# A change to a kernel

A Trainium2 kernel in raw Bass. Each change is traced through the code before it is run; then its result is given, and at the end why.

## The inputs

From the reference program:

~~~python
kernel_name = 'mk_early_fusion_d4_tok_img1024_r4_55c6be'
~~~

The reference program's inputs, by name, type and shape:

~~~text
x: float32 [32, 3, 96, 96]
txt: float32 [32, 32, 256]
L0_tok_W: float32 [256, 768]
L0_tok_b: float32 [256]
L0_attn_W_z: float32 [256, 256]
L0_attn_W_params: float32 [96, 256]
L0_attn_conv_w: float32 [256, 1, 4]
L0_attn_W_dt: float32 [256, 64]
L0_attn_b_dt: float32 [256]
L0_attn_A_log: float32 [256, 16]
L0_attn_D: float32 [256]
L0_attn_W_out: float32 [256, 256]
L0_ffn_Wg: float32 [256, 8]
L0_ffn_bg: float32 [8]
L0_ffn_W1: float32 [8, 256, 1024]
L0_ffn_W2: float32 [8, 1024, 256]
L0_ffn_W3: float32 [8, 256, 1024]
L1_attn_norm_w: float32 [256]
L1_attn_in_w: float32 [256, 512]
L1_attn_in_b: float32 [512]
L1_attn_conv_w: float32 [4, 256]
L1_attn_conv_b: float32 [256]
L1_attn_param_w: float32 [256, 768]
L1_attn_param_b: float32 [768]
L1_attn_skip: float32 [256]
L1_attn_out_w: float32 [256, 256]
L1_attn_out_b: float32 [256]
L1_ffn_fc1_A: float32 [64, 256, 64]
L1_ffn_fc1_B: float32 [64, 64, 1024]
L1_ffn_fc2_A: float32 [64, 1024, 64]
L1_ffn_fc2_B: float32 [64, 64, 256]
L1_ffn_fc1_logits: float32 [64]
L1_ffn_fc2_logits: float32 [64]
L2_attn_Wq: float32 [256, 256]
L2_attn_Wk: float32 [256, 256]
L2_attn_Wv: float32 [256, 256]
L2_attn_Wo: float32 [256, 256]
L2_ffn_Wg: float32 [256, 8]
L2_ffn_bg: float32 [8]
L2_ffn_We: float32 [8, 256, 256]
L2_ffn_be: float32 [8, 256]
L3_attn_Wq: float32 [256, 256]
L3_attn_Wk: float32 [64, 256]
L3_attn_Wv: float32 [64, 256]
L3_attn_Wo: float32 [256, 256]
L3_ffn_tile_sigs: float32 [8, 256]
L3_ffn_W: float32 [8, 256, 256]
L3_ffn_b: float32 [8, 256]
~~~

## The kernel

This version passes the check below. Parts that the changes do not touch are left out, as marked.

~~~python
from contextlib import ExitStack
import numpy as np
import concourse.bass as bass
from concourse import mybir
ALU = mybir.AluOpType
ACT = mybir.ActivationFunctionType
F32 = mybir.dt.float32
I32 = mybir.dt.int32
AX_X = mybir.AxisListType.X
P = 128
D = 256
HALVES = D // P
BATCH = 32
N_IMG = 36
N_TXT = 32
SEQ = N_IMG + N_TXT
TOKENS = BATCH * SEQ
TILES = TOKENS // P
CHUNK_BATCHES = [7, 7, 6, 6, 6]
# ... lines 20 to 22 left out
DUOS = (TILES + 1) // 2
DUO_END = [min(2 * P * (d + 1), TOKENS) for d in range(DUOS)]
DUO_TILES = [range(2 * d, min(2 * d + 2, TILES)) for d in range(DUOS)]
DUOS_OF = [[d for d in range(DUOS) if (CHUNK_END[c - 1] if c else 0) < DUO_END[d] <= CHUNK_END[c]] for c in range(CHUNKS)]
DUOS_IN = [-(-CHUNK_END[c] // (2 * P)) for c in range(CHUNKS)]
GROUPS = [(0, 4), (4, 8), (8, 12), (12, 16), (16, 17)]
NX = 6
# ... lines 30 to 34 left out
CONV = 4
EXPERTS = 8
HIDDEN = 1024
HT = HIDDEN // P
PRIMS = 64
RANK = 64
TOP_PRIMS = 32
PAIRS = TOP_PRIMS * RANK // P
PSLOTS = 6
PHALF = HIDDEN // 2
PASSES = 4
# ... lines 46 to 50 left out
GROUP = 4
HEAD = 16
HPAD = 32
SLOTS = 2
PIECES = 3
PROWS = 91
# ... lines 57 to 64 stand in the diff
L0A, L0F, L1A, L1F, L2A, L2F, L3A, L3F = range(8)
class Banks:
    def __init__(self, tensor, banks, tenants):
        self.tensor, self.banks, self.tenants = tensor, banks, tenants
        self.bank, self.before, self.planned = {}, {}, 0
    def plan(self, key, freed_by):
        bank = self.banks[self.planned % len(self.banks)]
        self.planned += 1
        self.bank[key], self.before[key] = bank, self.tenants.get(bank)
        self.tenants[bank] = freed_by
    def at(self, key):
        return self.tensor[:, self.bank[key], :]
    def wait_free(self, engine, key):
        if self.before[key]:
# ... lines 79 to 87 stand in the diff
        sems = {}
        def sem(name):
            if name not in sems:
                sems[name] = ctx.enter_context(nc.semaphore(name))
            return sems[name]
        h = sb("h", [P, TILES, D])
# ... lines 94 to 101 left out
        ones = sb("ones", [P, P])
# ... lines 103 to 142 left out
        be3 = sb("be3", [EXPERTS, D])
        wq3 = part(0, 4 * D, k=HALVES * GROUP).rearrange("p (k j) n -> p k j n", k=HALVES)
# ... lines 145 to 151 stand in the diff
        gate = sb("gate", [P, 6, TILES, EXPERTS])
        gcol = sb("gcol", [P, 8, TILES])
# ... lines 154 to 162 left out
        before = sb("before", [P, P])
        jrow = sb("jrow", [1, BLOCKS])
# ... lines 165 to 169 left out
        w2c = w_late[:, HALVES * HIDDEN:].rearrange("p (k n) -> p k n", k=HT)
        w_last = w_late[:].rearrange("p (e k n) -> p e k n", e=EXPERTS, k=HALVES)
        WORK = 25100
        work = sb("work", [P, WORK])
# ... lines 174 to 205 left out
        at0 = [0]
        def take(n):
            at0[0] += n
            assert at0[0] <= WORK
            return work[:, at0[0] - n:at0[0]]
# ... lines 211 to 223 stand in the diff
        gs = full()
        xr = full()
        up = carve(2 * HALVES * NMAX).rearrange("p (r m n) -> p r m n", r=2, m=HALVES)
# ... lines 227 to 261 left out
        h_ready = sem("h_ready")
# ... lines 263 to 266 left out
        A = Banks(psum, [0, 1, 2, 3, 4, 5], tenants)
# ... lines 268 to 272 left out
        CP = Banks(psum, [4, 5], tenants)
        pe_order = []
        def step(*what):
            pe_order.append(what)
# ... lines 277 to 285 left out
                        B.plan(("logits", router), (sem("logits_used"), router + 1))
# ... lines 287 to 292 left out
        def plan_h(key, block, c, ring=A):
# ... lines 294 to 298 left out
                W8.plan(("gateT", r, j), (sem("gateT_kept"), (r - 1) * CHUNKS + j + 1))
# ... lines 300 to 338 left out
        for k in range(CHUNKS * N_STATE):
# ... lines 340 to 346 left out
            if n == 2:
                for m in range(HALVES):
                    CW.plan(("w2c", c, m), (sem("cw_used"), 2 * c + m + 1))
                step("w2c", c)
            if k in UNIT_K:
                plan_units(1)
# ... lines 353 to 361 stand in the diff
            if j + 1 < BLOCKS:
                A.plan(("xT", j + 1), (sem("xT_kept"), j + 2))
                step("xT", j + 1)
            if j < BLOCKS:
# ... lines 366 to 369 left out
            if j:
                B.plan(("ey", j - 1), (sem("y_kept"), j))
# ... lines 372 to 475 left out
        def _(sp):
            def load(dst, name, signal):
                sp.dma_start(dst, t[name]).then_inc(sem(signal), 16)
# ... lines 479 to 481 left out
            for f, name in enumerate(("fc1_logits", "fc2_logits")):
                sp.dma_start(prow[:, f, :], t[name + "_row"].to_broadcast([PRIMS, PRIMS])).then_inc(
                    sem("prim_loaded"), 16)
                sp.dma_start(pcol[:, f, 0:1], t[name + "_col"]).then_inc(sem("prim_loaded"), 16)
            load(wtok, "wtok", "tok_loaded")
            load(tokb[:], "tokb", "tok_loaded")
            first_img = CHUNK_BATCHES[0] * N_IMG
# ... lines 489 to 501 stand in the diff
            for dst, name in ((bg0, "bg0"), (bg2, "bg2"), (first, "first")):
                sp.dma_start(dst[:], t[name].to_broadcast([P, EXPERTS])).then_inc(sem("gate_loaded"), 16)
            load(vec1[:], "vec1", "rest_loaded")
            load(ob1[:], "ob1", "rest_loaded")
            def load_unit(i):
                p, kt = divmod(i, PAIRS)
                f = p // 2
                if i >= PSLOTS:
                    sp.wait_ge(sem("tile_used"), i - PSLOTS + 1)
                for w in range(2):
# ... lines 512 to 514 left out
                    for dst, name in ((tile_long[i % PSLOTS], ("B1", "A2")[f] + f"_{p % 2}"),
                                      (tile_short[i % PSLOTS], ("A1", "B2")[f])):
                        sp.dma_start(dst[rows, :], t[name][bass.DynSlice(prim, 1)].rearrange("e p n -> (e p) n")).then_inc(
                            sem(f"slot{i % PSLOTS}"), 16)
            def load_c(k):
                c, n = divmod(k, N_STATE)
                if k >= CRING:
                    sp.wait_ge(sem("y_part"), 2 * (k - CRING) + 2)
                sp.dma_start(cbr[:, k % CRING, 0:ntok(c)], c_rows[n:n + 1, chunk(c)].to_broadcast([P, ntok(c)])).then_inc(
                    sem(f"c_loaded{k % CRING}"), 16)
            sp.wait_ge(sem("prim_w_kept"), 2)
            for i in range(EARLY):
                load_unit(i)
            sp.wait_ge(sem("par_kept"), CHUNKS)
            sp.dma_start(c_rows, pc[DT_RANK:DT_RANK + N_STATE, :]).then_inc(sem("c_stored"), 16)
            sp.wait_ge(sem("c_stored"), 16)
            sp.wait_ge(sem("u0_done"), 2 * CHUNKS)
            done = EARLY
            for k in range(CHUNKS * N_STATE):
                load_c(k)
                while done < PASSES * PAIRS and (done < EARLY + 2 or k + 2 in UNIT_K and UNIT_K[k + 2] + EARLY == done):
                    load_unit(done)
                    done += 1
            sp.wait_ge(sem("tile_used"), PASSES * PAIRS)
            for dst, name in ((win1, "win1"), (wp1, "wp1"), (wout1, "wout1"), (wq2, "wq2"), (wk2, "wk2"), (wv2, "wv2"),
# ... lines 540 to 550 stand in the diff
                return e, new
# ... lines 552 to 586 stand in the diff
            wait_all(sp, L2A)
            load(w_last, "we2", "we2_loaded")
            wait_all(sp, L3A)
            load(w_last, "we3", "we3_loaded")
            for d in range(DUOS):
                wait_h(sp, L3F + 1, d)
                i = DUO_TILES[d]
                sp.dma_start(out.rearrange("(i p) n -> p i n", p=P)[:, i[0]:i[-1] + 1, :], h[:, i[0]:i[-1] + 1, :]).then_inc(
                    sem("stored"), 16)
            sp.wait_ge(sem("stored"), 16 * DUOS)
        @block.tensor
        def _(pe):
            def product(dst, lhs, rhs, parts):
                for k in range(parts):
                    mm = pe.matmul(dst, lhs(k), rhs(k), start=(k == 0), stop=(k == parts - 1))
                return mm
            def ln(b, d):
                dst = ln_ring.get(b, A).wait_free(pe, ("ln", b, d))
                for i in DUO_TILES[d]:
                    pe.wait_ge(sem("nx"), TILES * b + i + 1)
                    src = xtok[:, 0, i] if b == L0F else nxr[:, i % NX]
                    for k in range(HALVES):
                        at = (i % 2) * D + k * P
                        tr = pe.transpose(dst[:, at:at + P], src[:, k * P:(k + 1) * P], ident[:])
# ... lines 611 to 617 stand in the diff
                        pe.wait_ge(sem("tok_kept"), 2 * c + 2)
                for i in DUO_TILES[d]:
# ... lines 620 to 623 left out
            def into_h(key, w, lhs, c, parts=HALVES, ring=A, bias=None):
                for d in DUOS_OF[c]:
                    dst = ring.wait_free(pe, (key, d))
                    for i in DUO_TILES[d]:
                        cols = dst[:, (i % 2) * D:(i % 2 + 1) * D]
                        for k in range(parts):
                            mm = pe.matmul(cols, lhs(k, slice(i * P, (i + 1) * P)), w[:, k, :], start=(k == 0),
                                           stop=(k == parts - 1 and bias is None))
                        if bias is not None:
                            mm = pe.matmul(cols, ones[0:1, :], bias, start=False, stop=True)
                    mm.then_inc(sem("to_h"), 1)
# ... lines 635 to 688 left out
            def w2c_(c):
# ... lines 690 to 692 left out
                for m in range(HALVES):
                    dst = CW.wait_free(pe, ("w2c", c, m))
                    pe.matmul(dst[:, 0:ntok(c)], a_t[lo:hi, 3, m * P:(m + 1) * P], pc[lo:hi, chunk(c)], start=True,
                              stop=True).then_inc(sem("cw_done"), 1)
            def out0(c):
                pe.wait_ge(sem("y_gated"), 2 * c + 2)
                into_h("out0", wout0, lambda k, cols: zs[:, k, cols], c, ring=CW)
# ... lines 700 to 706 stand in the diff
                dst = B.wait_free(pe, ("logits", r)) if d == 0 else B.at(("logits", r))
                for i in DUO_TILES[d]:
                    mm = product(dst[:, i * EXPERTS:(i + 1) * EXPERTS], lambda k: xn[:, k, i * P:(i + 1) * P],
                                 lambda k: w[:, k, :], HALVES)
                if d == DUOS - 1:
                    mm.then_inc(sem("logits_done"), 1)
            def gateT(r):
                pe.wait_ge(sem("gates"), r)
                for j in range(CHUNKS):
                    dst = W8.wait_free(pe, ("gateT", r, j))
                    for i in range(4 * j, min(4 * j + 4, TILES)):
                        tr = pe.transpose(dst[0:EXPERTS, (i - 4 * j) * P:(i - 4 * j + 1) * P], gate[:, 5, i, :], ident[:])
                    tr.then_inc(sem("gateT_done"), 1)
            def rank():
# ... lines 721 to 738 stand in the diff
                tr.then_inc(sem("xT_done"), 1)
            def e13(j):
                pe.wait_ge(sem(f"w13_loaded{j % 2}"), 32 * (j // 2 + 1))
                pe.wait_ge(sem("xT_kept"), j + 1)
                for q in range(2):
                    for w, (key, done) in enumerate((("e1", "e1_done"), ("e3", "e3_done"))):
                        dst = A.wait_free(pe, (key, j, q))
                        for i in range(4):
                            col = (4 * q + i) * P
                            mm = product(dst[:, i * P:(i + 1) * P], lambda k: w13[:, j % 2, w, k, col:col + P],
                                         lambda k: xT[:, j % 2, k, :], HALVES)
                        mm.then_inc(sem(done), 1)
            def ey(j):
                pe.wait_ge(sem("hidden"), 2 * (j + 1))
                pe.wait_ge(sem(f"w2_loaded{j % 2}"), 16 * (j // 2 + 1))
                dst = B.wait_free(pe, ("ey", j))
# ... lines 755 to 896 left out
            def pv3(b):
# ... lines 898 to 901 left out
                for g in range(KV_HEADS):
                    mm = pe.matmul(dst[g * HPAD:(g + 1) * HPAD, 0:GROUP * SEQ], vb3[0:SEQ, at3(b), g * HPAD:(g + 1) * HPAD],
                                   pT3[0:SEQ, g, :], start=True, stop=True, tile_position=(0, g * HPAD))
                mm.then_inc(sem("o3_done"), 1)
            def out3(c):
# ... lines 907 to 913 stand in the diff
            for name, *args in pe_order:
                steps[name](*args)
        @block.scalar
        def _(act):
            count = [0]
            def link(ins):
                count[0] += 1
                ins.then_inc(sem("act_chain"), 1)
                act.wait_ge(sem("act_chain"), count[0])
            def ln(b, ds=range(DUOS)):
                for d in ds:
                    n = len(DUO_TILES[d])
                    act.wait_ge(sem("tr_done"), DUOS * b + d + 1)
                    src = ln_ring.get(b, A).at(("ln", b, d))[:, 0:n * D].rearrange("p (t k n) -> p k t n", k=HALVES, n=P)
                    if b == L1A:
                        for k in range(HALVES):
                            ins = act.activation(xr[:, k, duo(d)].rearrange("p (t n) -> p t n", n=P), src[:, k], ACT.Copy,
                                                 scale=nw1[:, k:k + 1])
                    else:
                        ins = act.activation(xn[:, :, duo(d)].rearrange("p k (t n) -> p k t n", n=P), src, ACT.Copy)
# ... lines 934 to 936 left out
            def router_act(r):
                if r == 0:
                    act.wait_ge(sem("top_shift"), 1)
                    act.activation(gcol[:, 3], gcol[:, 2], ACT.Exp).then_inc(sem("top_exp"), 1)
                    return
                if r == 1:
                    act.wait_ge(sem("router_shift"), 1)
                    act.activation(gate[:, 0], gate[:, 0], ACT.Exp).then_inc(sem("router_exp"), 1)
# ... lines 945 to 954 left out
            for c in range(CHUNKS):
                nb = CHUNK_BATCHES[c]
                for m in range(HALVES):
                    act.wait_ge(sem("tok_done"), 2 * c + m + 1)
# ... lines 959 to 966 stand in the diff
                for m in range(HALVES):
# ... lines 968 to 974 left out
            def keep_comp(p):
                act.wait_ge(sem("tile_used"), (p + 1) * PAIRS)
                for j in range(2):
                    src = CP.at(("comp", p, j))
# ... lines 979 to 1000 left out
            for k in range(CHUNKS * N_STATE):
# ... lines 1002 to 1005 left out
                if k + 1 in UNIT_K:
                    i = UNIT_K[k + 1] + EARLY
                    act.wait_ge(sem(f"slot{i % PSLOTS}"), 64 * (i // PSLOTS + 1))
                    j = (i // PAIRS // 2) * PAIRS + i % PAIRS
                    act.activation(tile_short[i % PSLOTS], tile_short[i % PSLOTS], ACT.Copy,
                                   scale=wexp[:, j:j + 1]).then_inc(sem("late_scaled"), 1)
                for m in range(HALVES):
# ... lines 1013 to 1016 left out
                    act.activation(dst[:, :, 1:SEQ + 1], seqs(dtx[:, m, chunk(c)]), ACT.Exp,
# ... lines 1018 to 1029 stand in the diff
                    act.wait_ge(sem("e3_done"), 2 * (j - 1))
                copy(xT[:, j % 2], A.at(("xT", j))[:, 0:D].rearrange("p (k n) -> p k n", k=HALVES), "xT_kept")
            def keep_y(j):
                act.wait_ge(sem("ey_done"), j + 1)
# ... lines 1034 to 1041 stand in the diff
                    i = 2 * j + q
                    act.wait_ge(sem("e1_done"), i + 1)
# ... lines 1044 to 1050 left out
            for c in range(CHUNKS):
                for j in range(4):
                    src = A.at(("in1", c, j))[:, 0:ntok(c)]
                    act.wait_ge(sem("in1_done"), 4 * c + j + 1)
                    if j < 2:
                        if c >= 2:
                            act.wait_ge(sem("conv1"), 2 * (c - 2) + j + 1)
                        act.activation(up[:, c % 2, j, 0:ntok(c)], src, ACT.Identity, bias=inb1[:, j:j + 1]).then_inc(
# ... lines 1059 to 1099 left out
                    act.wait_ge(sem("o2_done"), 2 * c + m + 1)
                    copy(oT[:, m, chunk(c)], A.at(("o2", c, m))[:, 0:ntok(c)], "o2_kept")
# ... lines 1102 to 1108 stand in the diff
                    act.wait_ge(sem("s3_done"), PIECES * CHUNK_B0[c - 1])
                    act.wait_ge(sem("o3_done"), CHUNK_B0[c - 1])
                src = A.at(("k3", c))
                for g in range(KV_HEADS):
                    rows = slice(g * HPAD, (g + 1) * HPAD)
                    ins = act.activation(kblk[rows, at3(CHUNK_B0[c]):at3(CHUNK_B0[c]) + CHUNK_BATCHES[c], g, :],
                                         seqs(src[rows, 0:ntok(c)]), ACT.Copy)
                ins.then_inc(sem("k3_kept"), 1)
# ... lines 1117 to 1165 left out
        def _(dve):
            count = [0]
            def link(ins):
                count[0] += 1
                ins.then_inc(sem("dve_chain"), 1)
                dve.wait_ge(sem("dve_chain"), count[0])
# ... lines 1172 to 1191 left out
            def norm(b, g):
# ... lines 1193 to 1200 left out
                        dve.wait_ge(sem("tr_done"), DUOS * b + max(0, i // 2 - NX // 2 + 1))
                    r = rs[:, 1 if b == L1A else 0, i:i + 1]
                    dve.tensor_scalar(xtok[:, 0, i] if b == L0F else nxr[:, i % NX], h[:, i], mv[:, i, 0:1], r, ALU.subtract,
                                      ALU.mult).then_inc(sem("nx"), 1)
                if b in (L0F, L1A):
                    for i in range(t0, t1):
                        ins = dve.tensor_scalar(h[:, i], h[:, i], kept[:, 0, i:i + 1], kept[:, 1, i:i + 1], ALU.mult, ALU.add)
# ... lines 1208 to 1218 left out
            def conv(dst, src, taps, bias, signal):
# ... lines 1220 to 1224 left out
                for k in range(1, CONV):
                    ins = dve.scalar_tensor_tensor(d[:, :, k:SEQ], s[:, :, 0:SEQ - k], taps[:, CONV - 1 - k:CONV - k],
# ... lines 1227 to 1229 left out
                ins.then_inc(sem(signal), 1)
            def top1(src, dst, tmp, col):
                bc = lambda a: a.unsqueeze(2).to_broadcast([P, TILES, EXPERTS])
                link(dve.tensor_reduce(gcol[:, col], src, AX_X, ALU.max))
                link(dve.tensor_tensor(tmp, src, bc(gcol[:, col]), ALU.is_equal))
                link(dve.tensor_tensor(tmp, tmp, first[:].unsqueeze(1).to_broadcast([P, TILES, EXPERTS]), ALU.mult))
                link(dve.tensor_reduce(gcol[:, 7], tmp, AX_X, ALU.max))
                link(dve.tensor_tensor(dst, tmp, bc(gcol[:, 7]), ALU.is_equal))
# ... lines 1238 to 1258 stand in the diff
                link(dve.tensor_scalar(bexp[:, 0], bexp[:, 0], float(EXPERTS - 1), None, ALU.min))
# ... lines 1260 to 1271 stand in the diff
                    ins = dve.tensor_tensor(x, src, bias, ALU.add)
                else:
                    ins = dve.tensor_copy(x, src)
                ins.then_inc(sem("logits_used"), 1)
                dve.wait_ge(sem("logits_used"), r + 1)
                if r == 1:
                    link(dve.tensor_reduce(gcol[:, 2], x, AX_X, ALU.max))
                    dve.tensor_tensor(x, x, bc(gcol[:, 2]), ALU.subtract).then_inc(sem("router_shift"), 1)
# ... lines 1280 to 1298 left out
                        sem("chosen_weights"), 1)
# ... lines 1300 to 1434 left out
                    dve.scalar_tensor_tensor(ytmp[:, m, 0:ntok(c)], CW.at(("w2c", c, m))[:, 0:ntok(c)], skip0[:, m:m + 1],
                                             u0[:, m, chunk(c)], ALU.subtract, ALU.mult).then_inc(sem("cw_used"), 1)
# ... lines 1437 to 1470 left out
            before = to_h[0], count[0]
# ... lines 1472 to 1479 left out
            for j in range(BLOCKS):
                if j >= 2:
                    dve.wait_ge(sem("ey_done"), j - 1)
                for q in range(2):
                    i = 2 * j + q
                    dve.wait_ge(sem("e1_silu"), i + 1)
# ... lines 1486 to 1503 stand in the diff
                    dve.wait_ge(sem("in1_u"), 2 * c + m + 1)
                    if c >= 2:
# ... lines 1506 to 1562 left out
            def sum3(b):
                dve.wait_ge(sem("s3_exp"), b + 1)
                v = p3[0:PROWS, b % (AHEAD + 1)].rearrange("p i g s -> p (i g) s")
                total, inv = st3[0:PROWS, b % (AHEAD + 1), 1, :], st3[0:PROWS, b % (AHEAD + 1), 2, :]
                link(dve.tensor_reduce(total, v, AX_X, ALU.add))
                dve.reciprocal(inv, total).then_inc(sem("s3_sum"), 1)
# ... lines 1569 to 1579 left out
            router(2)
# ... lines 1581 to 1595 stand in the diff
            hv = hf.rearrange("p m (b t) -> p m b t", t=SEQ)
            for m in range(HALVES):
                ins = pool.tensor_copy(hv[:, m, :, N_IMG:SEQ], txt[:, m])
            ins.then_inc(sem("pool_setup"), 1)
            def ln(b, groups=range(len(GROUPS))):
                for g in groups:
                    t0, t1 = GROUPS[g]
                    v = rs[:, 0:2 if b == L1A else 1, t0:t1]
                    pool.wait_ge(sem("var_ready"), len(GROUPS) * b + g + 1)
                    pool.tensor_tensor(v, v, power[:].unsqueeze(2).to_broadcast(
                        [P, 2 if b == L1A else 1, t1 - t0]), ALU.pow).then_inc(sem("rstd_ready"), 1)
            ln(L0A)
            pool.wait_ge(sem("prim_w_kept"), 2)
            def scale_units(i0, i1):
                for i in range(i0, i1):
                    pool.wait_ge(sem(f"slot{i % PSLOTS}"), 64 * (i // PSLOTS + 1))
# ... lines 1612 to 1618 left out
            for m in range(HALVES):
                for n in range(N_STATE):
                    ins = pool.tensor_scalar(diag[:, m, n, :], ident[:], w_f[:, m, n:n + 1], None, ALU.mult)
            ins.then_inc(sem("diag_ready"), 1)
            scale_units(PAIRS, EARLY)
            for c in range(CHUNKS):
                for m in range(HALVES):
# ... lines 1626 to 1631 left out
                    pool.tensor_tensor(d[:, :, 2:SEQ + 1], u[:, :, 1:SEQ], u[:, :, 0:SEQ - 1], ALU.subtract).then_inc(
                        sem("steps_ready"), 1)
            for k in range(CHUNKS * N_STATE):
                c = k // N_STATE
                pool.wait_ge(sem(f"c_loaded{k % CRING}"), 16 * (k // CRING + 1))
                for m in range(HALVES):
# ... lines 1638 to 1640 left out
                        pool.wait_ge(sem("y_added"), g - RING + 1)
                    f = f_buf[:, g % RING, 0:CHUNK_BATCHES[c] * (SEQ + 1)].rearrange("p (b t) -> p b t", t=SEQ + 1)
# ... lines 1643 to 1664 stand in the diff
            pool.memset(kblk, 0.0).then_inc(sem("pool_setup"), 1)
            ln(L3A)
            for b in range(BATCH):
                pool.wait_ge(sem("s3_sum"), b + 1)
                v = p3[0:PROWS, b % (AHEAD + 1)].rearrange("p i g s -> p (i g) s")
                pool.tensor_tensor(v, v, st3[0:PROWS, b % (AHEAD + 1), 2, :].unsqueeze(2).to_broadcast(
# ... lines 1671 to 1683 left out
def layouts(i):
# ... lines 1685 to 1696 left out
    return {
        "xp": rows(patch), "wtok": rows(i["L0_tok_W"].T), "tokb": halves(i["L0_tok_b"]),
        "txt": halves(i["txt"].transpose(2, 0, 1)),
        "wz": rows(i["L0_attn_W_z"].T), "wpar": rows(wpar), "wdt": i["L0_attn_W_dt"].T,
        "wout0": rows(i["L0_attn_W_out"].T), "conv0": halves(i["L0_attn_conv_w"][:, 0]),
        "dtb": halves(i["L0_attn_b_dt"]), "alog": halves(i["L0_attn_A_log"]), "alogT": i["L0_attn_A_log"].T,
        "skip0": halves(i["L0_attn_D"]),
# ... lines 1704 to 1709 stand in the diff
        "fc2_logits_row": i["L1_ffn_fc2_logits"][None], "fc2_logits_col": i["L1_ffn_fc2_logits"][:, None],
        "wg0": rows(i["L0_ffn_Wg"]), "wg2": rows(i["L2_ffn_Wg"]), "sig3": rows(i["L3_ffn_tile_sigs"].T),
        "be2": i["L2_ffn_be"], "be3": i["L3_ffn_b"], "bg0": i["L0_ffn_bg"][None], "bg2": i["L2_ffn_bg"][None],
        "first": (EXPERTS - np.arange(EXPERTS)).astype(f32)[None],
        "ob1": i["L1_attn_out_b"][None], "win1": rows(i["L1_attn_in_w"]), "wp1": rows(i["L1_attn_param_w"]), "wout1": rows(i["L1_attn_out_w"]),
        "vec1": np.concatenate([v.reshape(P, -1) for v in vec], 1),
# ... lines 1716 to 1740 left out
    got = run_bass_kernel_spmd(nc, [arrays], core_ids=[0]).results[0]["out"]
    return np.ascontiguousarray(got.reshape(BATCH, SEQ, D))
~~~

## The check

Each version is built for the chip and then run in the instruction-level simulator with its race detector on. The run must end, and the outputs must be finite and agree with the reference within bounds. A version can fail by a data race, a semaphore race, a deadlock, NaN or inf, wrong values, a read of memory that it has not written, or a refusal by the build. The simulator fills memory that was never written with NaN and refuses most reads of bytes that still belong to an earlier tile.

## Change 1, to the kernel above

~~~diff
--- before.py
+++ after.py
@@ -57,8 +57,7 @@
 PIECE0 = [0, 91, 181]
 AHEAD = 3
 BLOCKS = SLOTS * TOKENS // P + EXPERTS - 1
-XR = 6
-TILES_IN = [64 * len(range(r, PASSES * PAIRS, PSLOTS)) for r in range(XR)]
+XR = 4
 EPS_LN = 1e-5
 EPS_RMS = 1e-6
 NEG = -1e30
@@ -79,9 +78,9 @@
             engine.wait_ge(*self.before[key])
         return self.at(key)
 def build(nc, t, out):
-    x_slots = nc.dram_tensor("x_slots", (BLOCKS * P, D), F32, kind="Internal").ap()
+    x_rows = nc.dram_tensor("x_rows", (TOKENS, D), F32, kind="Internal").ap()
     c_rows = nc.dram_tensor("c_rows", (N_STATE, TOKENS), F32, kind="Internal").ap()
-    y_slots = nc.dram_tensor("y_slots", (BLOCKS * P, D), F32, kind="Internal").ap()
+    y_rows = nc.dram_tensor("y_rows", (SLOTS * TOKENS + P, D), F32, kind="Internal").ap()
     with ExitStack() as ctx:
         def sb(name, shape, dt=F32):
             return ctx.enter_context(nc.sbuf_tensor(name, shape, dt))
@@ -145,7 +144,12 @@
         wk3 = part(4 * D, D, k=HALVES)
         wv3 = part(5 * D, D, k=HALVES)
         wo3 = part(6 * D, 4 * D, k=GROUP)
-        pos = sb("pos", [P, SLOTS, TILES], I32)
+        place = sb("place", [P, 2, SLOTS, TILES])
+        place_i = sb("place_i", [P, SLOTS, TILES], I32)
+        slot_of = sb("slot_of", [P, 3, BLOCKS])
+        row_of = sb("row_of", [P, 2, BLOCKS], I32)
+        tab = sb("tab", [P, SLOTS * TILES + 1 + P])
+        row_id, spare, count_up = tab[:, 0:SLOTS * TILES], tab[:, SLOTS * TILES:SLOTS * TILES + 1], tab[:, SLOTS * TILES + 1:]
         blk = sb("blk", [1, 2, BLOCKS], I32)
         ecol = sb("ecol", [P, 6, EXPERTS])
         ecol_i = sb("ecol_i", [P, EXPERTS], I32)
@@ -211,13 +215,14 @@
         w13 = take(2 * 2 * HALVES * HIDDEN).rearrange("p (r w k n) -> p r w k n", r=2, w=2, k=HALVES)
         w2 = take(2 * HT * D).rearrange("p (r k n) -> p r k n", r=2, k=HT)
         xtok = take(SLOTS * TILES * D).rearrange("p (s i n) -> p s i n", s=SLOTS, i=TILES)
+        onehot = xtok[:, 1].rearrange("p i n -> p (i n)").rearrange("p (s i q) -> p s i q", s=SLOTS, i=TILES)
+        in_block = work[:, at0[0]:at0[0] + SLOTS * TILES * 2 * BLOCKS].rearrange("p (i a j) -> p i a j", a=2, j=BLOCKS)
         xblk = take(XR * D).rearrange("p (r n) -> p r n", r=XR)
         xT = take(2 * D).rearrange("p (r k n) -> p r k n", r=2, k=HALVES)
         sq_flat = sq[:].rearrange("p r m n -> p (r m n)")
         sa = sq_flat[:, 0:2 * 4 * P].rearrange("p (r n) -> p r n", r=2)
         hm = take(2 * HIDDEN).rearrange("p (r k n) -> p r k n", r=2, k=HT)
         yblk = sq_flat[:, 8 * P:8 * P + 2 * D].rearrange("p (r n) -> p r n", r=2)
-        zeros = work[:, 24000:24000 + D]
         limit[0] = WORK - TOKENS
         cursor[0] = 0
         u1 = full()
@@ -353,9 +358,11 @@
             if n == N_STATE - 1:
                 plan_h("out0", L0A, c, CW)
         plan_ln(L0F, range(DUOS), 0)
-        A.plan(("rank",), (sem("rank_used"), 1))
-        A.plan(("count",), (sem("count_used"), 1))
+        A.plan(("rank",), (sem("placed"), 1))
+        A.plan(("count",), (sem("count_used"), 2))
         step("rank")
+        A.plan(("inv",), (sem("slots_known"), 3))
+        step("inv")
         A.plan(("xT", 0), (sem("xT_kept"), 1))
         step("xT", 0)
         for j in range(BLOCKS + 1):
@@ -489,13 +496,10 @@
             sp.dma_start(xp[:, :, 0:first_img], t["xp"][:, :, 0:first_img]).then_inc(sem("tok_loaded"), 16)
             sp.dma_start(xp[:, :, first_img:], t["xp"][:, :, first_img:]).then_inc(sem("xp_loaded"), 16)
             load(txt, "txt", "txt_loaded")
-            sp.wait_ge(sem("pool_setup"), 1)
-            sp.dma_start(x_slots.rearrange("(j p) d -> p j d", p=P),
-                         zeros.unsqueeze(1).to_broadcast([P, BLOCKS, D])).then_inc(sem("slots_cleared"), 16)
             for dst, name in ((wz, "wz"), (wpar, "wpar"), (wdt, "wdt"), (wout0, "wout0"), (conv0, "conv0"),
                               (dtb, "dtb"), (skip0, "skip0")):
                 load(dst[:], name, "l0_loaded")
-            for dst, name in ((before, "before"), (jrow, "jrow")):
+            for dst, name in ((before, "before"), (jrow, "jrow"), (tab, "tab")):
                 load(dst[:], name, "gate_loaded")
             for dst, name in ((wg0, "wg0"), (wg2, "wg2"), (sig3, "sig3"), (be2, "be2"), (be3, "be3")):
                 load(dst[:], name, "gate_loaded")
@@ -540,11 +544,6 @@
                               (wo2, "wo2")):
                 load(dst, name, "rest_loaded")
             wait_all(sp, L0F)
-            sp.wait_ge(sem("blocks_known"), 1)
-            def load_rows(j):
-                if j >= XR:
-                    sp.wait_ge(sem("xT_done"), j - XR + 1)
-                sp.dma_start(xblk[:, j % XR], x_slots[j * P:(j + 1) * P, :]).then_inc(sem(f"slot{j % XR}"), 16)
             def expert_of(j):
                 e = sp.value_load(blk[0:1, 0, j:j + 1], min_val=0, max_val=EXPERTS - 1)
                 new = sp.value_load(blk[0:1, 1, j:j + 1], min_val=0, max_val=1) > 0 if j >= 2 else None
@@ -552,35 +551,36 @@
             def load_w13(j):
                 if j >= 2:
                     sp.wait_ge(sem("e3_done"), 2 * (j - 1))
-                e, new = expert_of(j)
+                e, new = expert_of(j) if j else (0, None)
                 for dst, name in ((w13[:, j % 2, 0], "W1"), (w13[:, j % 2, 1], "W3")):
                     src = t[name][bass.DynSlice(e, 1)].rearrange("e p k n -> (e p) k n")
                     sp.dma_start(dst, src, cond=new).then_inc(sem(f"w13_loaded{j % 2}"), 16)
             def load_w2(j):
                 if j >= 2:
                     sp.wait_ge(sem("ey_done"), j - 1)
-                e, new = expert_of(j)
+                e, new = expert_of(j) if j else (0, None)
                 src = t["W2"][bass.DynSlice(e, 1)].rearrange("e p k n -> (e p) k n")
                 sp.dma_start(w2[:, j % 2], src, cond=new).then_inc(sem(f"w2_loaded{j % 2}"), 16)
-            def store_block(j):
-                sp.wait_ge(sem("y_kept"), j + 1)
-                sp.dma_start(y_slots[j * P:(j + 1) * P, :], yblk[:, j % 2]).then_inc(sem(f"y_stored{j % 2}"), 16)
-            for j in range(2):
-                load_w13(j)
-                load_w2(j)
-            sp.wait_ge(sem("scattered"), 16 * SLOTS * TILES)
-            for j in range(XR):
-                load_rows(j)
+            load_w13(0)
+            load_w2(0)
+            for t0, t1 in GROUPS:
+                sp.wait_ge(sem("nx"), TILES * L0F + t1)
+                sp.dma_start(x_rows.rearrange("(i p) d -> p i d", p=P)[:, t0:t1, :], xtok[:, 0, t0:t1, :]).then_inc(
+                    sem("x_stored"), 16)
+            sp.wait_ge(sem("blocks_known"), 1)
+            load_w13(1)
+            load_w2(1)
             for j in range(BLOCKS):
                 if j + 2 < BLOCKS:
                     load_w13(j + 2)
                 if 2 <= j + 1 < BLOCKS:
                     load_w2(j + 1)
-                if j:
-                    store_block(j - 1)
-                if j + XR < BLOCKS:
-                    load_rows(j + XR)
-            store_block(BLOCKS - 1)
+            for r in range(2):
+                sp.wait_ge(sem(f"y_stored{r}"), 16 * ((BLOCKS + 1 - r) // 2))
+            for g, (t0, t1) in enumerate(GROUPS):
+                for k in range(SLOTS):
+                    sp.dma_start(xtok[:, k, t0:t1, :], y_rows[k * TOKENS:(k + 1) * TOKENS].rearrange(
+                        "(i p) d -> p i d", p=P)[:, t0:t1, :]).then_inc(sem(f"gathered{g}"), 16)
             wait_all(sp, L1F)
             for dst, name in ((wq3, "wq3"), (wk3, "wk3"), (wv3, "wv3"), (wo3, "wo3")):
                 load(dst, name, "attn3_loaded")
@@ -611,7 +611,7 @@
                 tr.then_inc(sem("tr_done"), 1)
             def hT(d):
                 if d == 0:
-                    pe.wait_ge(sem("pool_setup"), 6)
+                    pe.wait_ge(sem("pool_setup"), 5)
                 dst = F.wait_free(pe, ("hT", d))
                 for c in range(CHUNKS):
                     if d in DUOS_OF[c]:
@@ -700,7 +700,7 @@
             def logits(r, d):
                 b = router_block[r]
                 if r == 0 and d == 0:
-                    pe.wait_ge(sem("gate_loaded"), 10 * 16)
+                    pe.wait_ge(sem("gate_loaded"), 11 * 16)
                     pe.wait_ge(sem("act_setup"), 3)
                 pe.wait_ge(sem("normed"), DUOS * b + d + 1)
                 w = (wg0[:], wg2[:], sgn3[:, 0])[r]
@@ -721,18 +721,21 @@
                 pe.wait_ge(sem("chosen"), 1)
                 pe.wait_ge(sem("prim_loaded"), 10 * 16)
                 dst = A.wait_free(pe, ("rank",))
-                pe.matmul(dst[:, 0:TILES * EXPERTS], before[:], gate[:, 4], start=True, stop=False)
-                for i in range(TILES - 1):
-                    n = TILES - 1 - i
-                    pe.matmul(dst[:, (i + 1) * EXPERTS:TILES * EXPERTS].rearrange("p (i e) -> p i e", e=EXPERTS),
-                              ones[:], gate[:, 4, i, :].unsqueeze(1).to_broadcast([P, n, EXPERTS]), start=False,
-                              stop=(i == TILES - 2))
+                pe.matmul(dst[:, 0:TILES * EXPERTS], before[:], gate[:, 4], start=True, stop=True)
                 dst = A.wait_free(pe, ("count",))
-                for i in range(TILES):
-                    mm = pe.matmul(dst[:, 0:EXPERTS], ones[:], gate[:, 4, i, :], start=(i == 0), stop=(i == TILES - 1))
-                mm.then_inc(sem("ranked"), 1)
+                pe.matmul(dst[:, 0:TILES * EXPERTS], ones[:], gate[:, 4], start=True, stop=True).then_inc(sem("ranked"), 1)
+            def inv():
+                pe.wait_ge(sem("weights_placed"), 1)
+                dst = A.wait_free(pe, ("inv",))
+                for k in range(SLOTS):
+                    pe.wait_ge(sem("placed"), k + 2)
+                    for i in range(TILES):
+                        g = k * TILES + i
+                        mm = pe.matmul(dst[:, 0:2 * BLOCKS], onehot[:, k, i, :], in_block[:, g].rearrange("p a j -> p (a j)"),
+                                       start=(g == 0), stop=(g == SLOTS * TILES - 1))
+                mm.then_inc(sem("inverted"), 1)
             def xT_(j):
-                pe.wait_ge(sem(f"slot{j % XR}"), TILES_IN[j % XR] + 16 * (j // XR + 1))
+                pe.wait_ge(sem("x_scaled"), j + 1)
                 dst = A.wait_free(pe, ("xT", j))
                 for m in range(HALVES):
                     tr = pe.transpose(dst[:, m * P:(m + 1) * P], xblk[:, j % XR, m * P:(m + 1) * P], ident[:])
@@ -907,7 +910,7 @@
                 pe.wait_ge(sem("o3_kept"), CHUNK_B0[c] + CHUNK_BATCHES[c])
                 into_h("out3", wo3, lambda k, cols: oT3[:, k, cols], c, GROUP)
             steps = {"ln": ln, "hT": hT, "tok": tok, "prims": prims, "guards": guards, "z": z, "dt": dt, "yacc": yacc,
-                     "w2c": w2c_, "out0": out0, "logits": logits, "gateT": gateT, "dbias": dbias, "rank": rank, "xT": xT_, "e13": e13, "ey": ey,
+                     "w2c": w2c_, "out0": out0, "logits": logits, "gateT": gateT, "dbias": dbias, "rank": rank, "inv": inv, "xT": xT_, "e13": e13, "ey": ey,
                      "in1": in1, "par1": par1, "out1": out1, "comp": comp, "f1": f1, "f2": f2, "qkv2": qkv2,
                      "s2": s2, "pT2": pT2, "o2": o2, "out2": out2, "dense": dense, "kv3": kv3, "q3": q3_,
                      "s3": s3, "pT3": pT3_, "pv3": pv3, "out3": out3}
@@ -959,8 +962,8 @@
                     act.activation(seqs(hf[:, m, chunk(c)])[:, :, 0:N_IMG],
                                    F.at(("tok", c, m))[:, 0:nb * N_IMG].rearrange("p (b t) -> p b t", t=N_IMG),
                                    ACT.Identity, bias=tokb[:, m:m + 1]).then_inc(sem("tok_kept"), 1)
-            act.wait_ge(sem("gate_loaded"), 10 * 16)
-            act.wait_ge(sem("pool_setup"), 5)
+            act.wait_ge(sem("gate_loaded"), 11 * 16)
+            act.wait_ge(sem("pool_setup"), 4)
             act.activation(sgn3[:, 0], sig3[:], ACT.Sign).then_inc(sem("act_setup"), 1)
             ln(L0A)
             for c in range(CHUNKS):
@@ -1018,12 +1021,12 @@
                                    scale=a_neg[:, m, n:n + 1]).then_inc(sem("decay"), 1)
             ln(L0F)
             router_act(0)
-            act.wait_ge(sem("chosen_weights"), 1)
-            for i in range(TILES):
-                act.wait_ge(sem("tr_done"), DUOS * L0F + i // 2 + 1)
-                for k in (1, 0):
-                    act.activation(xtok[:, k, i], xtok[:, 0, i], ACT.Copy,
-                                   scale=gcol[:, 5 + k, i:i + 1]).then_inc(sem("xtok_kept"), 1)
+            def scale_x(j):
+                if j == 0:
+                    act.wait_ge(sem("slots_known"), 3)
+                act.wait_ge(sem(f"row{j % XR}"), 16 * (j // XR + 1))
+                act.activation(xblk[:, j % XR], xblk[:, j % XR], ACT.Copy, scale=slot_of[:, 2, j:j + 1]).then_inc(
+                    sem("x_scaled"), 1)
             def keep_xT(j):
                 act.wait_ge(sem("xT_done"), j + 1)
                 if j >= 2:
@@ -1034,8 +1037,12 @@
                 if j >= 2:
                     act.wait_ge(sem(f"y_stored{j % 2}"), 16 * (j // 2))
                 copy(yblk[:, j % 2], B.at(("ey", j))[:, 0:D], "y_kept")
+            scale_x(0)
+            scale_x(1)
             keep_xT(0)
             for j in range(BLOCKS):
+                if j + 2 < BLOCKS:
+                    scale_x(j + 2)
                 if j + 1 < BLOCKS:
                     keep_xT(j + 1)
                 for q in range(2):
@@ -1102,7 +1109,7 @@
             ln(L2F)
             router_act(1)
             ln(L3A)
-            act.wait_ge(sem("pool_setup"), 7)
+            act.wait_ge(sem("pool_setup"), 6)
             def keep_kv3(c):
                 act.wait_ge(sem("k3_done"), c + 1)
                 if c >= 2:
@@ -1238,21 +1245,46 @@
             def places(oh1, oh2, tmp):
                 count, blocks, last, start, base = (ecol[:, i] for i in range(5))
                 dve.wait_ge(sem("ranked"), 1)
-                link(dve.tensor_copy(count, A.at(("count",))[:, 0:EXPERTS]))
+                by_expert = lambda i: gate[:, i].rearrange("p i e -> p (i e)")
+                split = lambda v: v.rearrange("p (e i) -> p e i", e=EXPERTS)
+                per_tile, upto, restart = by_expert(5), by_expert(0), by_expert(1)
+                dve.memset(restart, 1.0).then_inc(sem("count_used"), 1)
+                dve.wait_ge(sem("count_used"), 1)
+                dve.memset(split(restart)[:, :, 0:1], 0.0)
+                dve.tensor_copy(split(per_tile), A.at(("count",))[:, 0:TILES * EXPERTS].rearrange(
+                    "p (i e) -> p e i", e=EXPERTS)).then_inc(sem("count_used"), 1)
+                dve.wait_ge(sem("count_used"), 2)
+                link(dve.tensor_tensor_scan(upto, restart, per_tile, 0.0, ALU.mult, ALU.add))
+                link(dve.tensor_copy(count, split(upto)[:, :, TILES - 1]))
+                link(dve.tensor_tensor(upto, upto, per_tile, ALU.subtract))
                 link(dve.tensor_scalar(blocks, count, 1.0 / P, float(P - 1) / P - 0.5 + 1.0 / (2 * P), ALU.mult, ALU.add))
                 link(dve.tensor_copy(ecol_i[:], blocks))
                 link(dve.tensor_copy(blocks, ecol_i[:]))
                 link(dve.tensor_scalar(blocks, blocks, 1.0, None, ALU.max))
                 link(dve.tensor_tensor_scan(last, ones[:, 0:EXPERTS], blocks, 0.0, ALU.mult, ALU.add))
                 link(dve.tensor_tensor(start, last, blocks, ALU.subtract))
-                dve.tensor_scalar(base, start, float(P), None, ALU.mult).then_inc(sem("count_used"), 1)
-                dve.wait_ge(sem("count_used"), 1)
-                link(dve.tensor_tensor(gate[:, 0], A.at(("rank",))[:, 0:TILES * EXPERTS].rearrange(
-                    "p (i e) -> p i e", e=EXPERTS), base.unsqueeze(1).to_broadcast([P, TILES, EXPERTS]), ALU.add))
+                link(dve.tensor_scalar(base, start, float(P), None, ALU.mult))
+                link(dve.tensor_tensor(split(upto), split(upto), base.unsqueeze(2).to_broadcast([P, EXPERTS, TILES]), ALU.add))
+                link(dve.tensor_tensor(gate[:, 5], A.at(("rank",))[:, 0:TILES * EXPERTS].rearrange(
+                    "p (i e) -> p i e", e=EXPERTS), split(upto).rearrange("p e i -> p i e"), ALU.add))
                 for k, oh in enumerate((oh1, oh2)):
-                    link(dve.tensor_tensor(tmp, gate[:, 0], oh, ALU.mult))
+                    link(dve.tensor_tensor(tmp, gate[:, 5], oh, ALU.mult))
                     link(dve.tensor_reduce(gcol[:, k], tmp, AX_X, ALU.add))
-                dve.tensor_copy(pos[:], gcol[:, 0:SLOTS]).then_inc(sem("rank_used"), 1)
+                at, j_of, q_of = gcol[:, 0:SLOTS], place[:, 0], place[:, 1]
+                per_block = lambda a: a.unsqueeze(2).to_broadcast([P, SLOTS * TILES, BLOCKS])
+                link(dve.tensor_scalar(j_of, at, 1.0 / P, -0.5 + 1.0 / (2 * P), ALU.mult, ALU.add))
+                link(dve.tensor_copy(place_i[:], j_of))
+                link(dve.tensor_copy(j_of, place_i[:]))
+                link(dve.scalar_tensor_tensor(q_of, j_of, -float(P), at, ALU.mult, ALU.add))
+                link(dve.tensor_tensor(in_block[:, :, 1, :], per_block(j_of.rearrange("p s i -> p (s i)")),
+                                       count_up[:, 0:BLOCKS].unsqueeze(1).to_broadcast([P, SLOTS * TILES, BLOCKS]),
+                                       ALU.is_equal))
+                dve.tensor_tensor(in_block[:, :, 0, :], in_block[:, :, 1, :], per_block(row_id), ALU.mult).then_inc(
+                    sem("placed"), 1)
+                for k in range(SLOTS):
+                    dve.tensor_tensor(onehot[:, k], q_of[:, k].unsqueeze(2).to_broadcast([P, TILES, P]),
+                                      count_up.unsqueeze(1).to_broadcast([P, TILES, P]), ALU.is_equal).then_inc(
+                        sem("placed"), 1)
                 link(dve.tensor_tensor(bcmp[:], last[0:1].unsqueeze(1).to_broadcast([1, BLOCKS, EXPERTS]),
                                        jrow[:].unsqueeze(2).to_broadcast([1, BLOCKS, EXPERTS]), ALU.is_le))
                 link(dve.tensor_reduce(bexp[:, 0], bcmp[:], AX_X, ALU.add))
@@ -1260,12 +1292,23 @@
                 link(dve.tensor_tensor(bexp[:, 1, 2:BLOCKS], bexp[:, 0, 2:BLOCKS], bexp[:, 0, 0:BLOCKS - 2], ALU.not_equal))
                 link(dve.memset(bexp[:, 1, 0:2], 1.0))
                 dve.tensor_copy(blk[:], bexp[:]).then_inc(sem("blocks_known"), 1)
+                dve.wait_ge(sem("inverted"), 1)
+                got = A.at(("inv",))
+                v, late, src = got[:, 0:BLOCKS], slot_of[:, 0], slot_of[:, 1]
+                link(dve.tensor_scalar(late, v, float(TOKENS), float(TOKENS), ALU.is_gt, ALU.mult))
+                link(dve.scalar_tensor_tensor(src, v, -1.0, late, ALU.add, ALU.subtract))
+                link(dve.tensor_scalar(src, src, 0.0, None, ALU.max))
+                dve.tensor_copy(row_of[:, 0], src).then_inc(sem("slots_known"), 1)
+                link(dve.tensor_scalar(late, v, 0.0, spare, ALU.is_equal, ALU.mult))
+                link(dve.scalar_tensor_tensor(late, v, -1.0, late, ALU.add, ALU.add))
+                dve.tensor_copy(row_of[:, 1], late).then_inc(sem("slots_known"), 1)
+                dve.tensor_copy(slot_of[:, 2], got[:, BLOCKS:2 * BLOCKS]).then_inc(sem("slots_known"), 1)
             def router(r):
                 bc = lambda a: a.unsqueeze(2).to_broadcast([P, TILES, EXPERTS])
                 x, tmp, oh1, oh2, rest, res = (gate[:, i] for i in range(6))
                 dve.wait_ge(sem("logits_done"), r + 1)
                 if r == 0:
-                    dve.wait_ge(sem("gate_loaded"), 10 * 16)
+                    dve.wait_ge(sem("gate_loaded"), 11 * 16)
                 src = B.at(("logits", r))[:, 0:TILES * EXPERTS].rearrange("p (i e) -> p i e", e=EXPERTS)
                 if r < 2:
                     bias = (bg0, bg2)[r][:].unsqueeze(1).to_broadcast([P, TILES, EXPERTS])
@@ -1486,18 +1529,18 @@
                     dve.wait_ge(sem("e3_done"), i + 1)
                     dve.tensor_tensor(hm[:, j % 2, 4 * q:4 * q + 4, :].rearrange("p k n -> p (k n)"), sa[:, i % 2],
                                       A.at(("e3", j, q)), ALU.mult).then_inc(sem("hidden"), 1)
-            def sum_y(i):
-                dve.wait_ge(sem(f"gathered{i % 4}"), 16 * SLOTS * (i // 4 + 1))
-                dve.tensor_tensor(xtok[:, 0, i], xtok[:, 0, i], xtok[:, 1, i], ALU.add).then_inc(sem("y_summed"), 1)
+            flat = lambda v, d: v[:, DUO_TILES[d][0]:DUO_TILES[d][-1] + 1].rearrange("p t n -> p (t n)")
+            def sum_y(d):
+                dve.wait_ge(sem(f"gathered{d // 2}"), 16 * SLOTS)
+                dve.tensor_tensor(flat(xtok[:, 0], d), flat(xtok[:, 0], d), flat(xtok[:, 1], d), ALU.add).then_inc(
+                    sem("y_summed"), 1)
             dve.wait_ge(sem("h_x"), len(GROUPS))
             sum_y(0)
             for d in range(DUOS):
-                for i in DUO_TILES[d]:
-                    if i + 1 < TILES:
-                        sum_y(i + 1)
-                    dve.wait_ge(sem("y_summed"), i + 1)
-                    ins = dve.tensor_tensor(h[:, i], h[:, i], xtok[:, 0, i], ALU.add)
-                ins.then_inc(h_ready, 1)
+                if d + 1 < DUOS:
+                    sum_y(d + 1)
+                dve.wait_ge(sem("y_summed"), d + 1)
+                dve.tensor_tensor(flat(h, d), flat(h, d), flat(xtok[:, 0], d), ALU.add).then_inc(h_ready, 1)
                 stats(L1A, d)
             for c in range(CHUNKS):
                 for m in range(HALVES):
@@ -1581,15 +1624,14 @@
             dense(2, L3F)
         @block.gpsimd
         def _(pool):
-            pool.memset(zeros, 0.0).then_inc(sem("pool_setup"), 1)
             pool.memset(ident[:], 0.0).then_inc(sem("pool_setup"), 1)
             pool.memset(causal[:], 0.0).then_inc(sem("pool_setup"), 1)
-            pool.wait_ge(sem("pool_setup"), 3)
+            pool.wait_ge(sem("pool_setup"), 2)
             pool.affine_select(out=ident[:], in_=ident[:], compare_op=ALU.not_equal, fill=1.0, base=0,
                                pattern=[[-1, P]], channel_multiplier=1)
             pool.affine_select(out=causal[:], in_=causal[:], compare_op=ALU.is_ge, fill=NEG, base=0,
                                pattern=[[-1, SEQ]], channel_multiplier=1).then_inc(sem("pool_setup"), 1)
-            pool.wait_ge(sem("pool_setup"), 4)
+            pool.wait_ge(sem("pool_setup"), 3)
             pool.wait_ge(sem("dve_setup"), 1)
             pool.memset(gT[:, 0:1], 0.0).then_inc(sem("pool_setup"), 1)
             pool.wait_ge(sem("txt_loaded"), 16)
@@ -1643,22 +1685,27 @@
                     pool.tensor_tensor(seqs(ym[:, g % RING, 0:ntok(c)]), f[:, :, 1:SEQ + 1],
                                        seqs(cbr[:, k % CRING, 0:ntok(c)]), ALU.mult).then_inc(sem("y_part"), 1)
             ln(L0F)
-            pool.wait_ge(sem("slots_cleared"), 16)
-            pool.wait_ge(sem("rank_used"), 1)
-            for i in range(TILES):
-                pool.wait_ge(sem("xtok_kept"), SLOTS * (i + 1))
-                for k in range(SLOTS):
-                    pool.indirect_dma_start(x_slots, bass.IndirectOffsetOnAxis(pos[:, k, i:i + 1], 0), xtok[:, k, i],
-                                            None).then_inc(sem("scattered"), 16)
-            pool.wait_ge(sem("scattered"), 16 * SLOTS * TILES)
-            for r in range(2):
-                pool.wait_ge(sem(f"y_stored{r}"), 16 * ((BLOCKS + 1 - r) // 2))
-            for i in range(TILES):
-                if i >= 4:
-                    pool.wait_ge(sem(f"gathered{i % 4}"), 16 * SLOTS * (i // 4))
-                for k in range(SLOTS):
-                    pool.indirect_dma_start(xtok[:, k, i], None, y_slots, bass.IndirectOffsetOnAxis(
-                        pos[:, k, i:i + 1], 0)).then_inc(sem(f"gathered{i % 4}"), 16)
+            pool.wait_ge(sem("placed"), 1)
+            pool.wait_ge(sem("chosen_weights"), 1)
+            pool.tensor_tensor(in_block[:, :, 1, :], in_block[:, :, 1, :], gcol[:, 5:5 + SLOTS].rearrange(
+                "p s i -> p (s i)").unsqueeze(2).to_broadcast([P, SLOTS * TILES, BLOCKS]), ALU.mult).then_inc(
+                sem("weights_placed"), 1)
+            def gather(j):
+                if j >= XR:
+                    pool.wait_ge(sem("xT_done"), j - XR + 1)
+                pool.indirect_dma_start(xblk[:, j % XR], None, x_rows, bass.IndirectOffsetOnAxis(
+                    row_of[:, 0, j:j + 1], 0)).then_inc(sem(f"row{j % XR}"), 16)
+            pool.wait_ge(sem("x_stored"), 16 * len(GROUPS))
+            pool.wait_ge(sem("slots_known"), 1)
+            for j in range(XR):
+                gather(j)
+            pool.wait_ge(sem("slots_known"), 2)
+            for j in range(BLOCKS):
+                if j + XR < BLOCKS:
+                    gather(j + XR)
+                pool.wait_ge(sem("y_kept"), j + 1)
+                pool.indirect_dma_start(y_rows, bass.IndirectOffsetOnAxis(row_of[:, 1, j:j + 1], 0), yblk[:, j % 2],
+                                        None).then_inc(sem(f"y_stored{j % 2}"), 16)
             for b in (L1A, L1F, L2A, L2F):
                 ln(b)
             wait_all(pool, L2F)
@@ -1704,6 +1751,9 @@
         "lower": (idx[None, :] < idx[:, None]).astype(f32),
         "before": (np.arange(P)[:, None] < np.arange(P)[None, :]).astype(f32),
         "jrow": np.arange(BLOCKS, dtype=f32)[None],
+        "tab": np.concatenate([np.arange(SLOTS * TOKENS, dtype=f32).reshape(SLOTS * TILES, P).T + 1,
+                               SLOTS * TOKENS + 1 + np.arange(P, dtype=f32)[:, None],
+                               np.tile(np.arange(P, dtype=f32), (P, 1))], 1),
         "krow": np.tile(np.arange(TOP_PRIMS, dtype=f32), (PRIMS, 1)), "pidx": idx[:, None].astype(f32),
         "half": np.tile((np.arange(3 * RANK) // RANK == 1).astype(f32), (PRIMS, 1)),
         "fc1_logits_row": i["L1_ffn_fc1_logits"][None], "fc1_logits_col": i["L1_ffn_fc1_logits"][:, None],
~~~

### Trace

1. Hunks in order.
   - XR goes from 6 to 4; TILES_IN is removed.
   - DRAM `x_slots`/`y_slots` become `x_rows` (2176 rows) and `y_rows` (4352+128 rows).
   - SBUF: `pos` is replaced by `place`, `place_i`, `slot_of`, `row_of`, `tab`.
   - `work`: `onehot` is laid over `xtok[:,1]`, `in_block` over xblk/xT/hm; `zeros` is removed.
   - Ring A gains `inv`; the freeing semaphore of `rank` and the freeing value of `count` change.
   - SP: no clearing of slots, `tab` loaded, x rows stored, y rows read back by group.
   - PE: shorter rank and count, new `inv`, `xT_` waits on `x_scaled`.
   - ACT: `scale_x`.
   - DVE: `places` rewritten, `sum_y` works per duo.
   - Pool: one memset fewer, weight multiply, gathers and scatters.
   - `pool_setup` thresholds fall by one; `gate_loaded` rises to 11.

2. Sizes. TILES = 17, TOKENS = 2176, BLOCKS = 2*17+7 = 41, DUOS = 9. `work`: w13 8192, w2 4096, xtok 8704, giving 20992. Then xblk 1024, xT 512, hm 2048, giving 24576, under 25100. `in_block` needs 34*2*41 = 2788, ending at 23780. `onehot` needs 2*17*128 = 4352 = 17*256. Both fit.

3. Setup counts. `gate_loaded` has before, jrow, tab, five weights and three rows: 11, matching `11 * 16`. Pool increments: ident 1, causal 2, affine 3, gT 4, text 5, kblk 6. The waits 2, 3, 4, 5, 6 match. Any wait in a left-out line cannot be checked.

4. Ranks. `before` gives strict ranks inside a tile; `ones` against all of `gate[:, 4]` gives per-tile counts in 136 columns. The copy puts them expert-major. `restart` is 1.0 except at each expert's first tile, so the scan `restart*state + per_tile` restarts per expert. Is the second memset complete before the scan? It has no increment, but the following copy on DVE raises `count_used` to 2 before the scan. DVE waits `count_used` at 2 before the scan, and the copy follows the memset on the same in-order queue, so its increment covers the memset. Subtracting `per_tile` makes the prefix exclusive; base is added and the rank follows. `gate[:, 5]` is overwritten only after the linked subtract read it.

5. Slot arithmetic. With at = 128j+q, at/128 - 0.5 + 1/256 lies within 0.497 of j, so rounding gives j; q = at - 128j. `row_id` = 128g + p + 1. `in_block[..,0]` holds `row_id` at column j, `in_block[..,1]` the mask, then the weight. The matmul `onehot.T @ in_block` accumulated over 34 steps gives, at [q, j], row id or 0, and the weight. One bank, 82 columns, start only at g = 0. Correct.

6. Who orders these? DVE raises `placed` to 1 after reading plane 1; Pool waits that and `chosen_weights`, multiplies plane 1, raises `weights_placed`. PE waits `weights_placed`, then `placed` 2 and 3. Could DVE raise `chosen_weights` only after `places`, which now blocks on `inverted`? That would be a cycle. The call of `places` is in left-out lines, so this rests open; nothing printed shows it.

7. PSUM. `rank` is read before `placed` 1; `count` is read by the copy that raises `count_used` to 2; `inv` is last read by the increment to `slots_known` 3. Each freeing matches its plan. `xT` 0 takes another bank, so no collision is visible.

8. Index columns. late = TOKENS where v > 2176; src = v-1-late, so 4352 maps to 2175, and 0 becomes -1 clamped to 0. Destination: v-1 for real slots; for v = 0, -1 + 4353 + p = 4352 + p, at most 4479, inside 4480 rows. The linked order protects `late`. `spare` is a [P,1] operand beside an immediate, legal on VectorE; only v comes from PSUM.

9. Gather ring. `gather(0..3)` follow `slots_known` 1, after `inverted`, so PE has finished with `in_block` before xblk is written. Gather 4 waits `xT_done` 1. `row0` reaches 16 for j = 0 and 32 for j = 4, issued only after block 0 was scaled and transposed, so one DMA per semaphore is in flight. Last: j = 40 waits `row0` at 176, eleven uses. `x_rows` is fully stored: five groups, wait 80.

10. Deadlock in the loop? At ACT trip j, `scale_x(j+2)` needs gather j+2, issued at Pool trip j-2, after `y_kept` j-3 and `xT_done` of block j-2. ACT has passed those. `keep_y(j)` waits scatter j-2, which Pool issues after gather j+2. No cycle.

11. Scatter. yblk slots alternate; ACT reuses one after `y_stored` of j-2. Semaphore totals are 21 and 20, matching `(BLOCKS + 1 - r) // 2`. Within one scatter the rows are distinct. Across scatters, do empty slots collide? Blocks j and j+1 with both partition p empty name row 4352+p. If fewer than 40 blocks are occupied, 39 and 40 write all spare rows. `y_kept` 41 waits `y_stored0` (block 38) only, so nothing printed orders 39 against 40. The Trainium skill (DMA) says two DMAs on a queue are not ordered. These bytes are never read: SP reads rows 0 to 4351. Values are unaffected; a detector following actual indirect addresses could report it.

12. Earlier weight loads. `load_w13(0)` now runs after `wait_all(sp, L0F)` rather than after `blocks_known`. Expert 0 owns block 0, because blocks is at least 1, so the literal 0 is right. The region held layer-0 buffers; SP has also waited all `tile_used`. Whether `xn` lies there is in a left-out line; it also serves later layers, which favours separate storage.

13. Return path. SP waits both `y_stored`, then two DMAs per group raise `gathered{g}` to 32; DVE waits 32 for duo d at g = d//2, and duo 8 maps to group 4. `xtok[:,0]` was stored long before, `onehot` read before `inverted`. All 4352 rows are written. `h_ready` still rises once per duo.

14. Space: about 1.7 KB per partition more in new small tensors; the total cannot be formed.

15. Weighing. Arithmetic, counts and rings close. The riskiest access is the spare-row scatter of step 11, a possible race over bytes nobody reads; next is the hidden position of `chosen_weights` in step 6, then step 12. The reuse of `in_block` bytes as xblk is closed by `dve.wait_ge(sem("inverted"), 1)`. A pass is forecast, with a data race as the main alternative.

Verdict before the run: it passes the check (chance of passing: 63 in 100).

### Result

The version failed with a data race.

~~~text
RaceCondition: Single-core race (core 0)
WRITE(y_rows) without proper synchronization with prior op WRITE(y_rows) that updates y_stored0 to 304, but this WRITE only waited on y_stored0 >= 288. Both are SDMA packets (numbered per (queue, engine) ring, over the whole run, in the order their producers registered them): prior is packet #77 on SWDGE queue 0 (qPoolDynamic) engine 8; current is packet #78 on SWDGE queue 0 (qPoolDynamic) engine 8: same ring (engine 8), but no packet from #77 up to (not including) #78 carries DMB or WB, and a bit on the later packet itself orders nothing before it. Remedy: DMB or WB on the earlier packet (or  [cut]
Prior Instruction I-21119 :  PL DMACopy out=[dt.float32@y_rows_set:[[256, 4480], [1, 256]]] in=[dt.float32@sq_set+1024:[[1904, 128], [1, 256]], dt.int32@row_of_set+77:[[82, 128], [1, 1]], R[Pool_last_index_21117]] queue=qPoolDynamic mode=Copy oob_is_err=True cce_op=AluOpType.bypass single_packet=False ant_dge_precooked=False  update:S[y_stored0]+=16
Current Instruction I-21123 :  PL DMACopy out=[dt.float32@y_rows_set:[[256, 4480], [1, 256]]] in=[dt.float32@sq_set+1280:[[1904, 128], [1, 256]], dt.int32@row_of_set+78:[[82, 128], [1, 1]], R[Pool_last_index_21121]] queue=qPoolDynamic mode=Copy oob_is_err=True cce_op=AluOpType.bypass single_packet=False ant_dge_precooked=False  update:S[y_stored1]+=16
~~~

## Trying a fix

Step 11 found it. Offsets 77 and 78 are 41+36 and 41+37: blocks 36 and 37 scatter to shared `y_rows` spare rows. 304 is 16*19, block 36's completion; 288 is block 34's, from `keep_y(36)`. Pool must wait for the preceding scatter at every j.

~~~diff
--- before.py
+++ after.py
@@ -1705,4 +1705,6 @@
                     gather(j + XR)
                 pool.wait_ge(sem("y_kept"), j + 1)
+                if j:
+                    pool.wait_ge(sem(f"y_stored{(j - 1) % 2}"), 16 * ((j + 1) // 2))
                 pool.indirect_dma_start(y_rows, bass.IndirectOffsetOnAxis(row_of[:, 1, j:j + 1], 0), yblk[:, j % 2],
                                         None).then_inc(sem(f"y_stored{j % 2}"), 16)
~~~

At j = 37 Pool waits `y_stored0` at 304, and every other adjacent pair gets the matching wait. Each counts scatters already issued, so no cycle arises, and the next increment of that semaphore comes after the wait. The totals of 21 and 20 scatters and all space stay unchanged. The remaining risk is a later fault that the early stop hid, in the read-back into `xtok` or its reuse by layer 1 buffers. Chance of passing: 84 in 100.

The patched version passed the check.

The run confirms that one wait per neighbouring pair of scatters closes the race and that it hid no second fault under this check; the version was not run on a chip. It cures the fault at the price of all overlap between scatters, and holds back later gathers as well. "Pool must wait for the preceding scatter at every j" is too strong: block 0 has none, and separate spare rows per parity would do, since `keep_y(j)` already orders blocks j-2 and j.

## Why change 1 failed

The deciding rule is in the message and on the Trainium skill's DMA page: a later write on one ring is not ordered after an earlier one without a completion wait. Earlier neighbours had the same waits and went unreported, so the detector goes by the rows really written. Before the change no row of `y_slots` had two writers: `store_block(j)` wrote its own rows `j * P:(j + 1) * P` of `y_slots`. On a chip the output would be unharmed by this pair (not run): SP reads back rows 0 to 4351 only.

The trace in hindsight. Step 11 found the mechanism, then discounted it: "These bytes are never read ... Values are unaffected; a detector following actual indirect addresses could report it." A dead destination does not lower the risk here: the check lists a data race as a failure by itself, and two unordered writes are one. Step 15 then forecast a pass. Step 11 states the general case rightly, but follows it only for blocks 39 and 40 when wholly empty. The 41 blocks hold 5248 slots for 4352 rows, so 896 are always empty. The doubts in steps 6 and 12 did no harm under this check: the patched version leaves those lines as they are and passes.

To carry over. When an indirect scatter sends unused slots to dump rows, check that scatters which can be in flight together never share a dump row; under this check two unordered writes fail even where nothing reads the bytes.
